# A change to a kernel

A Trainium2 kernel in Tile for eight cores. Each change is traced through the code before it is run; then its result is given, and at the end why.

## The inputs

From the reference program:

~~~python
kernel_name = 'mk_early_fusion_d1_tok_img256_r4_0d6dc0'
~~~

The reference program's inputs, by name, type and shape, before any split over the cores:

~~~text
x: bfloat16 [2, 64, 128, 64]
txt: bfloat16 [2, 128, 64]
L0_tok_W: bfloat16 [64, 1152]
L0_attn_W_qkv: bfloat16 [64, 192]
L0_attn_b_qkv: bfloat16 [192]
L0_attn_W_out: bfloat16 [64, 64]
L0_attn_b_out: bfloat16 [64]
L0_ffn_ln1_w: bfloat16 [64]
L0_ffn_ln2_w: bfloat16 [64]
L0_ffn_wq: bfloat16 [64, 64]
L0_ffn_wk: bfloat16 [32, 64]
L0_ffn_wv: bfloat16 [32, 64]
L0_ffn_wo: bfloat16 [64, 64]
L0_ffn_router_w: bfloat16 [8, 64]
L0_ffn_w1: bfloat16 [8, 170, 64]
L0_ffn_w2: bfloat16 [8, 64, 170]
L0_ffn_w3: bfloat16 [8, 170, 64]
~~~

## The kernel

This version passes the check below. Parts that the changes do not touch are left out, as marked.

~~~python
import numpy as np
import ml_dtypes
from concourse import mybir
import concourse.bass as bass
BF = mybir.dt.bfloat16
F32 = mybir.dt.float32
FR = mybir.dt.float32r
H16 = mybir.dt.float16
I32 = mybir.dt.int32
ET = mybir.EngineType
ALU = mybir.AluOpType
ACTF = mybir.ActivationFunctionType
AX = mybir.AxisListType
GROUPS = [list(range(8))]
NE, HID = 8, 170
ROUNDS = [[0, 2], [1, 3, 7], [4, 5, 6, 8]]
def input_shard_spec():
    return {}
def _width(kb):
    return 144 - 16 * kb
def _tables():
    bf = ml_dtypes.bfloat16
# ... lines 23 to 26 left out
    for a in range(7):
        for h in range(2):
            for p in range(8):
                t = 8 * h + p
                for f in range(9):
                    cb[a * 18 + f, h, p, a] = np.cos(2 * np.pi * f * t / 16) / 4
                    if 0 < f < 8:
                        cb[a * 18 + 9 + f, h, p, a] = -np.sin(2 * np.pi * f * t / 16) / 4
    k = np.cos(np.pi * np.arange(4) / 8)
    fac = 1 + np.arange(20000) / 20000
    v = (fac[:, None] * k / 4).astype(np.float32)
    fac = float(fac[np.argmin(np.abs(v.astype(np.float16).astype(np.float32) / v - 1).max(axis=1))])
    cb *= fac
    cs = cb[:, 1].sum(axis=1)
    t0 = np.concatenate([cb.reshape(128, 112), cs.reshape(128, 7)], axis=1).astype(np.float16)
    zs = np.zeros((128, 64), np.float32)
    for j in range(2):
        zs[32 * j + 16, 32 * j:32 * j + 32] = 1
    sv = np.zeros((128, 16), np.float32)
    for p in range(128):
        if p % 64 >= 48:
            sv[p, p % 64 - 48] = 1
    t1 = np.concatenate([ident, pm, pm, zs, sv], axis=1).astype(bf)
    gs = np.zeros((8, 4, 128), np.float32)
    for j in range(4):
        gs[2 * j + 1, j, 0:64] = 1
        gs[2 * j, j, 64:128] = 1
    t2 = gs.reshape(8, 512).astype(bf)
    k = np.arange(1152)
    kpos = (128 * (k // 128) + 16 * ((k % 16) // 2) + 2 * ((k % 128) // 16) + k % 2).astype(np.float32).reshape(1, 1152)
    pc = np.zeros((8, 128, 120), np.float32)
    inv = 1.0 / 10000.0 ** (np.arange(0, 16, 2, dtype=np.float32) / 16)
    for i in range(8):
        for t in range(3):
# ... lines 61 to 83 left out
PAIRS = [(0, 2), (4, 6), (1, 3), (5, 7)]
def kernel(tc, ins, outs):
    nc = tc.nc
    V, S, T, G, SY = nc.vector, nc.scalar, nc.tensor, nc.gpsimd, nc.sync
# ... lines 88 to 95 left out
    pid_s = SY.partition_id()
    pid_a = S.partition_id()
    pid_g = G.partition_id()
    MAN = {ET.PE, ET.Activation, ET.DVE}
    redo, redo2 = tc.alloc_semaphore("redo"), tc.alloc_semaphore("redo2")
    with tc.sbuf_pool(name="sb", bufs=1) as sb:
        def tile(name, shape, dt=BF):
            return sb.tile(shape, dt, name=name)
        EP5 = tile("EP5", [128, 1], F32)
        EP6 = tile("EP6", [128, 1], F32)
        EP11 = tile("EP11", [128, 1], F32)
        SHIFT = tile("SHIFT", [128, 1], F32)
        EP38 = tile("EP38", [128, 1], F32)
        Wn = tile("Wn", [126, 9, 64])
        Wl = tile("Wl", [18, 64])
        TB0 = tile("TB0", [128, 119], H16)
        TB1 = tile("TB1", [128, 336])
        GS = tile("GS", [8, 512])
        MK = tile("MK", [128, 9, 128], F32)
        PC = tile("PC", [128, 120], F32)
        X = tile("X", [128, 2, 16, 64])
        XL = tile("XL", [128, 2, 64])
        TX = tile("TX", [32, 64])
        Wqkv = tile("Wqkv", [64, 192])
        Wout = tile("Wout", [64, 64])
        BQ = tile("BQ", [128, 192])
        BV = tile("BV", [64, 1])
        BO = tile("BO", [64, 1])
        LN = tile("LN", [128, 2])
        WQ3 = tile("WQ3", [128, 64])
        WO = tile("WO", [64, 64])
        RW = tile("RW", [8, 64])
        WA = tile("WA", [128, 8, 2, 64])
        WB = tile("WB", [64, 8, 2, 64])
        W2 = tile("W2", [64, 8, 192])
        WS = tile("WS", [128, 2, 64])
        HT = tile("HT", [128, 3, 128], F32)
        QC = tile("QC", [64, 2, 32])
        YNC = tile("YNC", [64, 2, 2, 128], H16)
        RK = tile("RK", [128, 3, 2, 4, 16], H16)
        RQ = tile("RQ", [128, 3, 2, 2, 4, 16], H16)
        VA = tile("VA", [128, 2, 9, 96], FR)
        ONE = tile("ONE", [128, 1])
        WOP = tile("WOP", [64, 2, 2, 32])
        OUT = tile("OUT", [128, 128])
        OUTC = tile("OUTC", [16, 128])
        PL1 = tile("PL1", [64, 2, 66])
        IDR = tile("IDR", [128, 128], FR)
        IDH = tile("IDH", [128, 128], H16)
        IDF = tile("IDF", [128, 128], F32)
        IDD = tile("IDD", [128, 64], F32)
        ZS = tile("ZS", [64, 64], FR)
        KQ = tile("KQ", [128, 2], F32)
        RHS1 = tile("RHS1", [128, 320], F32)
        RHS2 = tile("RHS2", [64, 192], F32)
        CVO = tile("CVO", [64, 1], F32)
        BQF = tile("BQF", [128, 192], F32)
        WO2 = tile("WO2", [64, 2, 64])
        RWT = tile("RWT", [64, 8], F32)
        W13 = tile("W13", [128, 8, 192])
        W2A = tile("W2A", [128, 8, 64])
        W2B = tile("W2B", [128, 4, 64])
        with tc.manual_schedule(engines=MAN | {ET.SP}):
            G.memset(EP5[:], 1e-5)
            G.memset(EP6[:], 1e-6)
            G.memset(EP11[:], 1e-11)
            G.memset(SHIFT[:], -4.0)
            G.memset(EP38[:], 1.2e-38)
            W = ins["L0_tok_W"]
            x2 = x.rearrange("b c t v -> c b t v")
            SY.dma_start(out=Wn[:], in_=W[0:63, :].rearrange("(g a) (f c) -> (a f) g c", a=7, f=18))
            SY.dma_start(out=Wl[:], in_=W[63:64, :].rearrange("a (f c) -> (a f) c", f=18))
            S.dma_start(out=TB0[:], in_=t0_d[:, :])
            S.dma_start(out=PC[:], in_=pc_d[bass.ds(pid_a, 1), :, :].rearrange("a p f -> (a p) f"))
            SY.dma_start(out=X[0:64], in_=x2[:, :, bass.ds(pid_s * 16, 16), :])
            S.dma_start(out=X[64:128, :, 0:8, :], in_=x2[:, :, bass.ds(pid_a * 16 + 8, 8), :])
            halo = 16 * ((pid_g + 1) % 8)
            G.dma_start(out=X[64:128, :, 8:16, :], in_=x2[:, :, bass.ds(halo, 8), :])
            S.preload_act_table_set("natural_log_exp_and_others")
            SY.dma_start(out=TB1[:], in_=t1_d[:, :])
            G.dma_start(out=Wqkv[:], in_=ins["L0_attn_W_qkv"][:, :])
            tv = txt.rearrange("b (t i u) c -> b t i u c", i=8, u=2)
            SY.dma_start(out=TX[:], in_=tv[:, :, bass.ds(pid_s, 1), :, :].rearrange("b t i u c -> b t (i u) c"))
            SY.dma_start(out=XL[64:128], in_=x2[:, :, 127, :])
            G.dma_start(out=Wout[:], in_=ins["L0_attn_W_out"][:, :])
            G.dma_start(out=BQ[:], in_=ins["L0_attn_b_qkv"][:].unsqueeze(0).to_broadcast([128, 192]))
# ... lines 182 to 219 left out
            G.tensor_copy(PdF[:], Pd)
            G.memset(W2[:, :, 170:192], 0.0)
            G.dma_start(out=W2[:, :, 0:170], in_=ins["L0_ffn_w2"].rearrange("e c h -> c e h"))
            G.memset(RK[:], 0.0)
            G.memset(RQ[:], 0.0)
            G.memset(KQ[:], 0.0)
            G.memset(WOP[:], 0.0)
            G.tensor_copy(WOP[:, :, :, 0:16], WO[:].rearrange("p (g a d) -> p a g d", a=2, g=2))
            G.tensor_copy(ZS[:], TB1[0:64, 256:320])
            pp_cm = tc.psum_pool(name="p1", bufs=1)
            pp = pp_cm.__enter__()
            def pa(shape, dt=F32, tag="a", bufs=3):
                return pp.tile(shape, dt, tag=tag, bufs=bufs, name=tag)
            WP = pa([128, 8, 64])
            WSP = pa([128, 64])
            for h in range(2):
                for g in range(9):
# ... lines 237 to 241 left out
            WE = tile("WE", [128, 8, 2, 64])
            S.activation(WE[:, :, 0, :], WP[:], ACTF.Copy, scale=unscale)
            V.scalar_tensor_tensor(WE[:, 0:4, 1, :], in0=WP[:, 0:4], scalar=unscale, in1=WE[:, 0:4, 0, :], op0=ALU.mult, op1=ALU.subtract)
            V.scalar_tensor_tensor(WE[:, 4:8, 1, :], in0=WP[:, 4:8], scalar=unscale, in1=WE[:, 4:8, 0, :], op0=ALU.mult, op1=ALU.subtract)
# ... lines 246 to 248 left out
            HP = [pa([128, 128]), pa([128, 128])]
            def tokens(n, p0, p1):
                for p in range(p0, p1):
                    T.matmul(HP[n][:], lhsT=WE[:, p].rearrange("q a o -> q (a o)"), rhs=X[:, :, 8 * n + p, :], start=p == 0, stop=n == 0 and p == 7)
# ... lines 253 to 268 left out
            TXP = pa([64, 32], BF, tag="w", bufs=2)
# ... lines 270 to 285 left out
            PS1 = [pp.tile([128, 320], F32, tag="tri", bufs=3, name="PS1") for t in range(3)]
# ... lines 287 to 298 left out
            lnf = tile("lnf", [128, 2], F32)
# ... lines 300 to 303 left out
            WQT = tile("WQT", [64, 128], F32)
# ... lines 305 to 310 left out
            T.matmul(w_ps5[:], lhsT=PdF[:, 0:64], rhs=WQT[:], start=True, stop=True)
            S.copy(RHS2[:, 0:128], w_ps5[:])
            G.tensor_copy(RHS2[:, 128:192], RHS1[0:64, 256:320])
            for b in range(1):
                wo_ps = pa([64, 2, 64], BF, tag="w", bufs=2)
                for a in range(2):
                    T.transpose(wo_ps[:, a, :], WOP[:, a].rearrange("p g d -> p (g d)"), id64)
                S.copy(WO2[:], wo_ps[:])
            rw_ps = pa([64, 8], BF, tag="w", bufs=2)
            T.transpose(rw_ps[:], RW[:], ident[0:8, 0:8])
            S.activation(RWT[:], rw_ps[:], ACTF.Copy, scale=lnf[0:64, 1:2])
            def expert_weights(e2):
                wp = pa([128, 2, 192], BF, tag="w", bufs=2)
                for k in range(2):
                    e = 2 * e2 + k
                    T.transpose(wp[:, k, 0:128], WA[:, e].rearrange("p a c -> p (a c)"), ident)
                    T.transpose(wp[:, k, 128:192], WB[:, e].rearrange("p a c -> p (a c)"), id64)
                S.activation(W13[:, 2 * e2:2 * e2 + 2, :], wp[:], ACTF.Copy, scale=lnf[:, 1:2])
            expert_weights(0)
            QKV = tile("QKV", [128, 3, 192], H16)
            S2t = tile("S2t", [128, 3, 2, 64])
# ... lines 332 to 336 left out
            rk4 = tile("rk4", [128, 5], F32)
            V.tensor_scalar(rk4[:, 0:3], sums[:, :, 1], 1e-7, None, op0=ALU.add)
            V.reciprocal(rk4[:, 0:3], rk4[:, 0:3])
            V.tensor_tensor(rk4[:, 3:5], rk4[:, 2:3].to_broadcast([128, 2]), PC[:, 114:116], op=ALU.mult)
# ... lines 341 to 347 left out
            BB = tile("BB", [128, 3, 64], F32)
# ... lines 349 to 352 left out
            KV = [KVa, KVb]
# ... lines 354 to 359 left out
            for t in range(2):
                for b in range(2):
                    sl = slice(64 * b, 64 * b + 64)
                    T.matmul(KV[b][:, 64:65], lhsT=K2s[sl, t, :], rhs=ONE[sl], start=False, stop=False, skip_group_check=True)
            for b in range(2):
                T.matmul(KV[b][:, 64:65], lhsT=K2s[0:32, 2 + b, :], rhs=ONE[0:32], start=False, stop=True, skip_group_check=True)
            V.tensor_copy(PL1[:, 0, 0:65], KVa[:, 0:65])
            S.copy(PL1[:, 1, 0:65], KVb[:, 0:65])
            EV1 = tile("EV1", [64, 8, 132])
            with tc.collective(replica_groups=GROUPS, shared_outs=[EV1[:]], sems=1) as cc:
                (s1,) = cc.sems
                n = cc.remote_dma_broadcast_einops(EV1[:], PL1[:].rearrange("p a f -> p (a f)"), remote_sem=s1, repeat="R p f -> S p R f")
                cc.wait_inc(s1, n, acquire=[EV1[:]])
            expert_weights(1)
            H1P = [pa([64, 160]), pa([64, 128])]
            h1 = [H1P[0][:, 0:128], H1P[1][:], H1P[0][:, 128:160]]
            for t in range(3):
                m = 128 if t < 2 else 32
                T.matmul(h1[t], lhsT=IDD[:], rhs=HT[:, t, 0:m], start=t < 2, stop=False, skip_group_check=True)
                T.matmul(h1[t], lhsT=BB[:, t, :], rhs=IDF[:, 0:m], start=False, stop=False, skip_group_check=True)
            for t in range(3):
                V.scalar_tensor_tensor(S2t[:, t, 0, :], in0=QKV[:, t, 0:64], scalar=1.0, in1=QKV[:, t, 0:64], op0=ALU.mult, op1=ALU.mult, accum_out=sums[:, t, 0:1])
            q4s = tile("q4s", [128, 3], F32)
            den = tile("den", [128, 3], F32)
            for t in range(3):
                S.activation(sqj[:], S2t[:, t, 0, :], ACTF.Square, accum_out=q4s[:, t:t + 1])
            V.tensor_scalar(den[:], sums[:, :, 0], 1e-7, 1e-12, op0=ALU.add, op1=ALU.mult)
            S.activation(q4s[:], q4s[:], ACTF.Ln, bias=EP38[:])
            S.activation(q4s[:], q4s[:], ACTF.Exp, scale=0.5)
            V.tensor_tensor(den[:], q4s[:], den[:], op=ALU.max)
            V.reciprocal(den[:], den[:])
            Q2 = tile("Q2", [128, 3, 64])
            V.tensor_tensor(Q2[:], S2t[:, :, 0, :], den[:].unsqueeze(2).to_broadcast([128, 3, 64]), op=ALU.mult)
            QTP = pa([64, 3, 128], BF)
            for t in range(3):
                T.transpose(QTP[:, t, :], Q2[:, t, :], ident)
            Q2T = tile("Q2T", [64, 3, 128])
            S.copy(Q2T[:], QTP[:])
            for b in range(2):
                S.copy(QC[:, b, 16 * b:16 * b + 16], QTP[:, 2, 16 * b:16 * b + 16])
            M2P = pa([64, 2, 64], tag="w", bufs=2)
            for b in range(2):
                for r in range(8):
# ... lines 403 to 422 left out
            PS2 = [pp.tile([128, 192], F32, tag="tri", bufs=3, name="PS2") for t in range(3)]
            for t in range(3):
                T.matmul(PS2[t][:], lhsT=H1T[:, t, :], rhs=RHS2[:], start=True, stop=True)
            var2 = tile("var2", [128, 3], F32)
            r2 = tile("r2", [128, 3], F32)
            sc = tile("sc", [128, 3], F32)
            for t in range(3):
                S.activation(sqj[:], PS2[t][:, 128:192], ACTF.Square, accum_out=var2[:, t:t + 1])
            S.activation(sc[:], var2[:], ACTF.Ln, bias=EP11[:], scale=1.000001)
            S.activation(sc[:], sc[:], ACTF.Exp, scale=-0.5)
            rot = tile("rot", [128, 3, 6, 2, 2, 8], F32)
            ra = tile("ra", [128, 3, 6, 2, 8], F32)
            for t in range(3):
                V.tensor_tensor(rot[:, t].rearrange("p h s u d -> p h s (u d)"), PS2[t][:, 0:96].rearrange("p (h d) -> p h d", h=6).unsqueeze(2).to_broadcast([128, 6, 2, 16]),
                                PC[:, 32 * t:32 * t + 32].rearrange("p (s d) -> p s d", s=2).unsqueeze(1).to_broadcast([128, 6, 2, 16]), op=ALU.mult)
            for h0, h1_ in ((4, 6), (0, 4)):
# ... lines 439 to 452 left out
            KTP = [pa([128, 160], H16), pa([128, 128], H16)]
# ... lines 454 to 457 left out
            PL2 = tile("PL2", [128, 2, 144], H16)
            def by_query(dst, n):
                return dst[:, :, 0:128].rearrange("p b (v n) -> p n b v", n=2)[:, n]
            def by_batch(src):
                return src.rearrange("p (b v) -> p b v", b=2)
            V.tensor_copy(by_query(PL2, 0), by_batch(KTP[0][:, 0:128]))
# ... lines 464 to 474 left out
            V.tensor_copy(RQv[:, :, :, 0, :], qf[:])
            S.copy(RQv[:, :, :, 1, :], qf[:])
            V.tensor_tensor(RQv[:, :, :, 2, :], qf[:], RQv[:, :, :, 0, :], op=ALU.subtract)
            V.tensor_reduce(n2[:, 0:6], kq2[:, 0:6, :], axis=AX.X, op=ALU.add)
            G.tensor_tensor(kq2[:, 6:18, :], qf[:].rearrange("p t h d -> p (t h) d"), qf[:].rearrange("p t h d -> p (t h) d"), op=ALU.mult)
            V.tensor_reduce(KQ[:, 0:1], n2[:, 0:6], axis=AX.X, op=ALU.max)
            QT = tile("QT", [128, 2, 2, 144], H16)
            RQf = RQ[:].rearrange("p t a g u d -> p t a (g u d)")
            QP = [pa([128, 320], H16), pa([128, 256], H16)]
            for a in range(2):
# ... lines 485 to 487 left out
            for a in range(2):
                V.tensor_copy(by_query(QT[:, :, a, :], 0), by_batch(QP[0][:, 128 * a:128 * a + 128]))
                S.copy(by_query(QT[:, :, a, :], 1), by_batch(QP[1][:, 128 * a:128 * a + 128]))
                V.tensor_copy(QT[:, :, a, 128:144], by_batch(QP[0][:, 256 + 32 * a:288 + 32 * a]))
            S.activation(r2[:], var2[:], ACTF.Ln, bias=EP5[:])
            S.activation(r2[:], r2[:], ACTF.Exp, scale=-0.5)
            EVK = tile("EVK", [128, 8], F32)
            with tc.collective(replica_groups=GROUPS, shared_outs=[EVK[:]], sems=1) as cc:
                (s4,) = cc.sems
                n = cc.remote_dma_broadcast_einops(EVK[:].unsqueeze(2), KQ[:, 0:1], remote_sem=s4, repeat="R p f -> S p R f")
                cc.wait_inc(s4, n, acquire=[EVK[:]])
            hc2 = tile("hc2", [128, 3, 64], F32)
            for t in range(3):
                S.copy(hc2[:, t, :], PS2[t][:, 128:192])
            expert_weights(2)
            expert_weights(3)
            gx = tile("gx", [128, 3, 64], F32)
            w2p = pa([128, 8, 64], BF, tag="w", bufs=2)
            for e in range(8):
                T.transpose(w2p[:, e, :], W2[:, e, 0:128], id64)
            S.copy(W2A[:], w2p[:])
            w2q = pa([128, 4, 64], BF, tag="w", bufs=2)
            for j, (ea, eb) in enumerate(PAIRS):
                T.transpose(w2q[0:64, j, :], W2[:, ea, 128:192], id64)
                T.transpose(w2q[64:128, j, :], W2[:, eb, 128:192], id64)
            S.copy(W2B[:], w2q[:])
            pp_cm.__exit__(None, None, None)
            pp_cm = tc.psum_pool(name="p2", bufs=1)
            pp = pp_cm.__enter__()
            G.memset(VA[:, 0].bitcast(F32), 0.0)
            G.memset(VA[:, 1].bitcast(F32), 0.0)
            G.memset(VA[:, :, :, 16:17].bitcast(F32), 1.0)
            G.memset(VA[:, :, :, 80:81].bitcast(F32), 1.0)
            G.memset(YNC[:], 0.0)
            G.dma_start(out=MK[:].rearrange("p k f -> p (k f)"), in_=kp_d[:, :].to_broadcast([128, 1152]))
            KT = tile("KT", [128, 2, 9, 128], H16)
            def kt_copy(eng, b, k0, k1):
                (eng.copy if eng is S else eng.tensor_copy)(
                    KT[:, b, k0:k1, :].rearrange("p k (r u) -> p k r u", u=16),
                    EV2[:, :, 144 * b + 16 * k0:144 * b + 16 * k1].rearrange("p r (k u) -> p k r u", u=16))
            kt_copy(V, 0, 0, 3)
            kt_copy(S, 0, 3, 6)
            kt_copy(V, 0, 6, 9)
            kt_copy(G, 1, 0, 5)
            kt_copy(G, 1, 5, 9)
            YP = [pp.tile([64, 2, 144], F32, name="YP%d" % b) for b in range(2)]
            SP_, PT, OFF = {}, {}, {}
            def scores(b, rd):
                sp = pp.tile([128, 2, 512], F32, name="sp", tag="sp", bufs=2)
                off, offs = 0, []
                for kb in ROUNDS[rd]:
                    w = _width(kb)
                    for g in range(2):
                        T.matmul(sp[:, g, off:off + 2 * w], lhsT=KT[64 * g:64 * g + 64, b, kb, :],
                                 rhs=QT[64 * g:64 * g + 64, b, :, 16 * kb:144], start=True, stop=True)
                    offs.append(off)
                    off += 2 * w
                SP_[b, rd], OFF[b, rd] = sp, (offs, off)
            def probs(b, rd):
                offs, used = OFF[b, rd]
                pt = sb.tile([128, 2, 512], FR, name="pt", tag="pt", bufs=3)
                S.activation(pt[:, :, 0:used], SP_[b, rd][:, :, 0:used], ACTF.Exp, bias=SHIFT[:])
                for kb, o in zip(ROUNDS[rd], offs):
                    blk = pt[:, :, o:o + 2 * _width(kb)].rearrange("p g (a q) -> p g a q", a=2)[:, :, :, 0:16]
                    V.tensor_tensor(blk, blk, PC[:, 98:114].unsqueeze(1).unsqueeze(1).to_broadcast([128, 2, 2, 16]), op=ALU.mult)
                PT[b, rd] = pt
            def values(b):
                vp = [pp.tile([128, 9, 16], F32, name="vp%d" % g, tag="m", bufs=2) for g in range(2)]
                for kb in range(9):
                    for g in range(2):
                        sl = slice(64 * g, 64 * g + 64)
                        T.matmul(vp[g][:, kb, :], lhsT=KT[sl, b, kb, :], rhs=TB1[sl, 320:336], start=True, stop=True)
                for g in range(2):
                    V.tensor_copy(VA[:, b, :, 64 * g:64 * g + 16], vp[g][:])
            def outputs(b, rd):
                for kb, o in zip(ROUNDS[rd], OFF[b, rd][0]):
                    w = _width(kb)
                    for g in (1, 0):
                        T.matmul(YP[b][0:64 if g else 32, :, 16 * kb:144], lhsT=VA[:, b, kb, 32 * g:32 + 64 * g], rhs=PT[b, rd][:, g, o:o + 2 * w],
                                 start=(kb, g) == (0, 1), stop=(kb, g) == (8, 0), skip_group_check=True)
            YN = tile("YN", [64, 2, 2, 144], H16)
            YS = tile("YS", [64, 2, 2, 144], FR)
            ZR = tile("ZR", [64, 2, 2, 144], F32)
            def normalise(b):
                zp = [pp.tile([64, 144], F32, name="zp%d" % a, tag="m", bufs=2) for a in range(2)]
                for a in range(2):
                    V.tensor_copy(YS[:, b, a, :], YP[b][:, a, :])
                    T.matmul(zp[a][:], lhsT=ZS[:], rhs=YS[:, b, a, :], start=True, stop=True)
                    S.activation(ZR[:, b, a, :], zp[a][:], ACTF.Ln)
                for a in range(2):
                    S.activation(ZR[:, b, a, :], ZR[:, b, a, :], ACTF.Exp, scale=-1.0)
                    V.tensor_tensor(YN[:, b, a, :], YS[:, b, a, :], ZR[:, b, a, :], op=ALU.mult)
            KQ2 = tile("KQ2", [128, 2], F32)
            kqm = tile("kqm", [1, 2], F32)
            safe = tile("safe", [1, 1], I32)
# ... lines 583 to 585 left out
            values(0)
            for k in range(6):
                probs(*order[k])
                if k == 0:
                    for t in range(3):
                        V.tensor_scalar(gx[:, t, :], hc2[:, t, :], r2[:, t:t + 1], 8.0, op0=ALU.mult, op1=ALU.mult)
                if k + 2 < 6:
                    scores(*order[k + 2])
                if k == 1:
                    V.tensor_reduce(n2[:, 6:18], kq2[:, 6:18, :], axis=AX.X, op=ALU.add)
                    V.tensor_reduce(KQ2[:, 1:2], n2[:, 6:18], axis=AX.X, op=ALU.max)
                    V.tensor_reduce(KQ2[:, 0:1], EVK[:], axis=AX.X, op=ALU.max)
                if k == 2:
                    values(1)
                    kqt = pp.tile([1, 2, 128], F32, name="kqt", tag="m", bufs=2)
                    for u in range(2):
                        T.matmul(kqt[:, u, :], lhsT=KQ2[:, u:u + 1], rhs=IDF[:], start=True, stop=True)
                    V.tensor_reduce(kqm[:], kqt[:], axis=AX.X, op=ALU.max)
                    V.tensor_tensor(kqm[:, 0:1], kqm[:, 0:1], kqm[:, 1:2], op=ALU.mult)
                    V.tensor_scalar(safe[:], kqm[:, 0:1], SAFE2, None, op0=ALU.is_le)
                if k == 5:
                    normalise(0)
                outputs(*order[k])
                if k == 4:
                    is_safe = nc.values_load(safe[:], min_val=0, max_val=1)
            s8 = pp.tile([128, 2, 512], F32, name="s8", tag="sp", bufs=2)
            s8v = s8[:].rearrange("p a (k f) -> p (a k) f", f=128)
            s1_ = pp.tile([128, 288], F32, name="s1_", tag="m", bufs=2)
            MKC = tile("MKC", [16, 9, 128], F32)
            junk = tile("junk", [128, 8, 128], F32)
            RM = [tile("RM0", [128, 2, 4, 2], F32), tile("RMC", [16, 2, 4, 2], F32)]
            NM = [tile("NM0", [128, 2, 4], F32), tile("NMC", [16, 2, 4], F32)]
            NMT = tile("NMT", [4, 2, 144], F32)
            NB = tile("NB", [128, 2, 2, 2, 144], F32)
            ptr = tile("ptr", [128, 2, 512], FR)
            count = [0]
            def do(eng, method, *args, wait=True, **kw):
                if count[0] and wait:
                    eng.wait_ge(redo, count[0])
                getattr(eng, method)(*args, **kw).then_inc(redo, 1)
                count[0] += 1
            count2 = [0]
            def do2(eng, method, *args, wait=True, **kw):
                if count2[0] and wait:
                    eng.wait_ge(redo2, count2[0])
                getattr(eng, method)(*args, **kw).then_inc(redo2, 1)
                count2[0] += 1
            with tc.If(is_safe < 1):
                with tc.tile_critical(name="rowmax"):
# ... lines 635 to 637 left out
                    for b in range(2):
                        for g in range(2):
                            sl = slice(64 * g, 64 * g + 64)
                            for a in range(2):
                                for u, (q0, m, mk) in enumerate(((0, 128, MK), (128, 16, MKC))):
                                    for h in range(2):
                                        do(T, "matmul", s8[0:m, h, :], lhsT=QT[sl, b, a, q0:q0 + m], rhs=KT[sl, b, 4 * h:4 * h + 4, :], start=True, stop=True, wait=h == 0)
                                    do(T, "matmul", s1_[0:m, 0:128], lhsT=QT[sl, b, a, q0:q0 + m], rhs=KT[sl, b, 8, :], start=True, stop=True, wait=False)
                                    do(V, "tensor_tensor_reduce", junk[0:m], s8v[0:m], mk[0:m, 0:8, :], 1.0, -3.0e38, ALU.add, ALU.max, RM[u][:, a, 2 * b + g, 0:1])
                                    do(V, "tensor_tensor_reduce", junk[0:m, 0, :], s1_[0:m, 0:128], mk[0:m, 8, :], 1.0, -3.0e38, ALU.add, ALU.max, RM[u][:, a, 2 * b + g, 1:2])
# ... lines 648 to 657 left out
            with tc.If(is_safe < 1):
                with tc.tile_critical(name="redo"):
                    for b, rd in order:
                        offs, used = OFF[b, rd]
                        for k, (kb, o) in enumerate(zip(ROUNDS[rd], offs)):
                            w = _width(kb)
                            for g in range(2):
                                do2(T, "matmul", s8[:, g, o:o + 2 * w], lhsT=KT[64 * g:64 * g + 64, b, kb, :],
                                    rhs=QT[64 * g:64 * g + 64, b, :, 16 * kb:144], start=True, stop=True, wait=k == 0 and g == 0)
                        for kb, o in zip(ROUNDS[rd], offs):
                            sv = s8[:, :, o:o + 2 * _width(kb)].rearrange("p g (a q) -> p g a q", a=2)
# ... lines 669 to 674 left out
                        for k, (kb, o) in enumerate(zip(ROUNDS[rd], offs)):
                            w = _width(kb)
                            for g in (1, 0):
                                do2(T, "matmul", YP[b][0:64 if g else 32, :, 16 * kb:144], lhsT=VA[:, b, kb, 32 * g:32 + 64 * g], rhs=ptr[:, g, o:o + 2 * w],
                                    start=(kb, g) == (0, 1), stop=(kb, g) == (8, 0), skip_group_check=True, wait=k == 0 and g == 1)
                    s2v = s1_[0:64, :].rearrange("p (a q) -> p a q", a=2)
                    do2(V, "tensor_copy", YS[:, 0], YP[0][:])
                    do2(T, "matmul", s2v, lhsT=ZS[:], rhs=YS[:, 0], start=True, stop=True)
                    do2(S, "activation", ZR[:, 0], s2v, ACTF.Ln)
                    do2(S, "activation", ZR[:, 0], ZR[:, 0], ACTF.Exp, scale=-1.0)
                    do2(V, "tensor_tensor", YN[:, 0], YS[:, 0], ZR[:, 0], op=ALU.mult)
            normalise(1)
            for b in range(2):
                V.tensor_copy(YNC[:, b, :, 16 * b:16 * b + 16], YN[:, b, :, 128:144])
            op_ = pp.tile([128, 3, 64], F32, name="op_", tag="m", bufs=2)
            for n in range(2):
                for b in range(2):
                    for a in range(2):
                        T.matmul(op_[64 * b:64 * b + 64, n, :], lhsT=YN[:, b, a, n:128:2], rhs=WO2[:, a, :], start=a == 0, stop=a == 1, skip_group_check=True)
            for b in range(2):
                for a in range(2):
                    T.matmul(op_[:, 2, :], lhsT=YNC[:, b, a, :], rhs=WO2[:, a, :], start=(a, b) == (0, 0), stop=(a, b) == (1, 1), skip_group_check=True)
            xr = tile("xr", [128, 3, 64], F32)
            V.tensor_tensor(xr[:], op_[:], gx[:], op=ALU.add)
            pp_cm.__exit__(None, None, None)
            pp_cm = tc.psum_pool(name="p3", bufs=1)
# ... lines 701 to 711 left out
            acc = pp.tile([128, 4, 64], F32, name="acc")
# ... lines 713 to 716 left out
            ftp = [pp.tile([64, 160], F32, name="ftp0", tag="a", bufs=3), pp.tile([64, 128], F32, name="ftp1", tag="a", bufs=3)]
# ... lines 718 to 723 left out
            FTR = tile("FTR", [64, 3, 128], F32)
# ... lines 725 to 734 left out
            LP = pp.tile([128, 3, 8], F32, name="LP", tag="a", bufs=3)
# ... lines 736 to 740 left out
            E = tile("E", [128, 3, 8], F32)
            EM = tile("EM", [128, 3, 8], F32)
# ... lines 743 to 754 left out
            GF = tile("GF", [128, 4, 288])
            WGT = tile("WGT", [8, 288])
            def parts_of(c):
                kind, idx = chunks[c]
                return [(idx, 0, 128)] if kind == "A" else [(PAIRS[idx][0], 0, 64), (PAIRS[idx][1], 64, 64)]
            SIL, HPS = {}, {}
            def up(c):
                hp = pp.tile([128, 2, 512], F32, name="hp", tag="hp", bufs=2)
                for u in range(2):
                    lo = 0 if chunks[c + u][0] == "A" else 128
                    for e, q0, m in parts_of(c + u):
                        bb = 0 if e % 2 == 0 else 64
                        T.matmul(hp[q0:q0 + m, u, 0:288], lhsT=W13[bb:bb + 64, e, lo:lo + m], rhs=FT2[bb:bb + 64, :], start=True, stop=True)
                sil = sb.tile([128, 2, 288], BF, name="sil", tag="sil", bufs=3)
                S.activation(sil[:], hp[:, :, 0:288], ACTF.Silu)
                SIL[c], SIL[c + 1] = sil[:, 0, :], sil[:, 1, :]
            def gate(j):
                gp = pp.tile([128, 288], F32, name="gp", tag="a", bufs=3)
                T.matmul(gp[:], lhsT=GS[:, 128 * j:128 * j + 128], rhs=WGT[:], start=True, stop=True)
                V.tensor_tensor(GF[:, j, :], FT2[:], gp[:], op=ALU.mult)
            H3, HH = {}, {}
            def lin(c):
                h3s = [pp.tile([128, 288], F32, name="h3", tag="a", bufs=3) for u in range(2)]
# ... lines 778 to 786 left out
                for u in range(2):
                    hh = sb.tile([128, 288], BF, name="hh", tag="hh", bufs=4)
                    V.tensor_tensor(hh[:], SIL[c + u], h3s[u][:], op=ALU.mult)
                    HH[c + u] = hh
            def down(c):
                kind, idx = chunks[c]
                w2 = W2A[:, idx, :] if kind == "A" else W2B[:, idx, :]
                hh = HH[c]
                for t in range(2):
                    T.matmul(acc[:, t, :], lhsT=hh[:, 128 * t:128 * t + 128], rhs=w2, start=False, stop=c == 11, skip_group_check=True)
                for u in range(2):
                    T.matmul(acc[0:16, 2 + u, :], lhsT=hh[:, 256 + u:288:2], rhs=w2, start=False, stop=c == 11, skip_group_check=True)
            up(0)
            up(2)
            wgp = pp.tile([8, 288], BF, name="wgp", tag="a", bufs=3)
# ... lines 802 to 822 left out
            EVC = tile("EVC", [16, 8, 128])
# ... lines 824 to 834 left out
~~~

## The check

Each version is built for the chip and then run in the instruction-level simulator with its race detector on. The run must end, and the outputs must be finite and agree with the reference within bounds. A version can fail by a data race, a semaphore race, a deadlock, NaN or inf, wrong values, a read of memory that it has not written, or a refusal by the build. The simulator fills memory that was never written with NaN and refuses most reads of bytes that still belong to an earlier tile. Tile gives a tile its slot at its first write; tiles of one tag take their slots in the order in which the code first writes them, while other ready work may be reordered; a deadlock over slots is found when the kernel is built.

## Change 1, to the kernel above

~~~diff
--- before.py
+++ after.py
@@ -104,8 +104,10 @@
         EP5 = tile("EP5", [128, 1], F32)
         EP6 = tile("EP6", [128, 1], F32)
         EP11 = tile("EP11", [128, 1], F32)
+        LN8 = tile("LN8", [128, 1], F32)
         SHIFT = tile("SHIFT", [128, 1], F32)
         EP38 = tile("EP38", [128, 1], F32)
+        FZ = tile("FZ", [128, 512])
         Wn = tile("Wn", [126, 9, 64])
         Wl = tile("Wl", [18, 64])
         TB0 = tile("TB0", [128, 119], H16)
@@ -156,22 +158,24 @@
         W2A = tile("W2A", [128, 8, 64])
         W2B = tile("W2B", [128, 4, 64])
         with tc.manual_schedule(engines=MAN | {ET.SP}):
+            V.memset(FZ[:], 0.0)
             G.memset(EP5[:], 1e-5)
             G.memset(EP6[:], 1e-6)
             G.memset(EP11[:], 1e-11)
             G.memset(SHIFT[:], -4.0)
+            G.memset(LN8[:], float(np.log(8.0)))
             G.memset(EP38[:], 1.2e-38)
             W = ins["L0_tok_W"]
             x2 = x.rearrange("b c t v -> c b t v")
             SY.dma_start(out=Wn[:], in_=W[0:63, :].rearrange("(g a) (f c) -> (a f) g c", a=7, f=18))
             SY.dma_start(out=Wl[:], in_=W[63:64, :].rearrange("a (f c) -> (a f) c", f=18))
             S.dma_start(out=TB0[:], in_=t0_d[:, :])
+            S.preload_act_table_set("natural_log_exp_and_others")
             S.dma_start(out=PC[:], in_=pc_d[bass.ds(pid_a, 1), :, :].rearrange("a p f -> (a p) f"))
             SY.dma_start(out=X[0:64], in_=x2[:, :, bass.ds(pid_s * 16, 16), :])
-            S.dma_start(out=X[64:128, :, 0:8, :], in_=x2[:, :, bass.ds(pid_a * 16 + 8, 8), :])
+            SY.dma_start(out=X[64:128, :, 0:8, :], in_=x2[:, :, bass.ds(pid_s * 16 + 8, 8), :])
             halo = 16 * ((pid_g + 1) % 8)
             G.dma_start(out=X[64:128, :, 8:16, :], in_=x2[:, :, bass.ds(halo, 8), :])
-            S.preload_act_table_set("natural_log_exp_and_others")
             SY.dma_start(out=TB1[:], in_=t1_d[:, :])
             G.dma_start(out=Wqkv[:], in_=ins["L0_attn_W_qkv"][:, :])
             tv = txt.rearrange("b (t i u) c -> b t i u c", i=8, u=2)
@@ -228,8 +232,13 @@
             G.tensor_copy(ZS[:], TB1[0:64, 256:320])
             pp_cm = tc.psum_pool(name="p1", bufs=1)
             pp = pp_cm.__enter__()
-            def pa(shape, dt=F32, tag="a", bufs=3):
+            def pa(shape, dt=F32, tag="a", bufs=2):
                 return pp.tile(shape, dt, tag=tag, bufs=bufs, name=tag)
+            wtile = [pp.tile([128, 512], F32, tag="warm", bufs=1, name="warm")]
+            def warm(*cols):
+                for n in cols:
+                    T.matmul(wtile[0][:, 0:n], lhsT=FZ[:, 0:128], rhs=FZ[:, 0:n], start=True, stop=True, skip_group_check=True)
+            warm(512, 512, 512)
             WP = pa([128, 8, 64])
             WSP = pa([128, 64])
             for h in range(2):
@@ -319,13 +328,16 @@
             rw_ps = pa([64, 8], BF, tag="w", bufs=2)
             T.transpose(rw_ps[:], RW[:], ident[0:8, 0:8])
             S.activation(RWT[:], rw_ps[:], ACTF.Copy, scale=lnf[0:64, 1:2])
-            def expert_weights(e2):
+            def expert_weights(e2, eng=None):
                 wp = pa([128, 2, 192], BF, tag="w", bufs=2)
                 for k in range(2):
                     e = 2 * e2 + k
                     T.transpose(wp[:, k, 0:128], WA[:, e].rearrange("p a c -> p (a c)"), ident)
                     T.transpose(wp[:, k, 128:192], WB[:, e].rearrange("p a c -> p (a c)"), id64)
-                S.activation(W13[:, 2 * e2:2 * e2 + 2, :], wp[:], ACTF.Copy, scale=lnf[:, 1:2])
+                if eng is V:
+                    V.tensor_scalar(W13[:, 2 * e2:2 * e2 + 2, :], wp[:], lnf[:, 1:2], None, op0=ALU.mult)
+                else:
+                    S.activation(W13[:, 2 * e2:2 * e2 + 2, :], wp[:], ACTF.Copy, scale=lnf[:, 1:2])
             expert_weights(0)
             QKV = tile("QKV", [128, 3, 192], H16)
             S2t = tile("S2t", [128, 3, 2, 64])
@@ -370,7 +382,6 @@
                 (s1,) = cc.sems
                 n = cc.remote_dma_broadcast_einops(EV1[:], PL1[:].rearrange("p a f -> p (a f)"), remote_sem=s1, repeat="R p f -> S p R f")
                 cc.wait_inc(s1, n, acquire=[EV1[:]])
-            expert_weights(1)
             H1P = [pa([64, 160]), pa([64, 128])]
             h1 = [H1P[0][:, 0:128], H1P[1][:], H1P[0][:, 128:160]]
             for t in range(3):
@@ -379,6 +390,9 @@
                 T.matmul(h1[t], lhsT=BB[:, t, :], rhs=IDF[:, 0:m], start=False, stop=False, skip_group_check=True)
             for t in range(3):
                 V.scalar_tensor_tensor(S2t[:, t, 0, :], in0=QKV[:, t, 0:64], scalar=1.0, in1=QKV[:, t, 0:64], op0=ALU.mult, op1=ALU.mult, accum_out=sums[:, t, 0:1])
+            expert_weights(1, V)
+            expert_weights(2, V)
+            expert_weights(3, V)
             q4s = tile("q4s", [128, 3], F32)
             den = tile("den", [128, 3], F32)
             for t in range(3):
@@ -390,7 +404,7 @@
             V.reciprocal(den[:], den[:])
             Q2 = tile("Q2", [128, 3, 64])
             V.tensor_tensor(Q2[:], S2t[:, :, 0, :], den[:].unsqueeze(2).to_broadcast([128, 3, 64]), op=ALU.mult)
-            QTP = pa([64, 3, 128], BF)
+            QTP = pa([64, 3, 128], BF, tag="w")
             for t in range(3):
                 T.transpose(QTP[:, t, :], Q2[:, t, :], ident)
             Q2T = tile("Q2T", [64, 3, 128])
@@ -430,6 +444,9 @@
                 S.activation(sqj[:], PS2[t][:, 128:192], ACTF.Square, accum_out=var2[:, t:t + 1])
             S.activation(sc[:], var2[:], ACTF.Ln, bias=EP11[:], scale=1.000001)
             S.activation(sc[:], sc[:], ACTF.Exp, scale=-0.5)
+            S.activation(r2[:], var2[:], ACTF.Ln, bias=EP5[:])
+            S.activation(r2[:], r2[:], ACTF.Exp, scale=-0.5, bias=LN8[:])
+            gx = tile("gx", [128, 3, 64], F32)
             rot = tile("rot", [128, 3, 6, 2, 2, 8], F32)
             ra = tile("ra", [128, 3, 6, 2, 8], F32)
             for t in range(3):
@@ -478,6 +495,15 @@
             V.tensor_reduce(n2[:, 0:6], kq2[:, 0:6, :], axis=AX.X, op=ALU.add)
             G.tensor_tensor(kq2[:, 6:18, :], qf[:].rearrange("p t h d -> p (t h) d"), qf[:].rearrange("p t h d -> p (t h) d"), op=ALU.mult)
             V.tensor_reduce(KQ[:, 0:1], n2[:, 0:6], axis=AX.X, op=ALU.max)
+            w2p = pa([128, 8, 64], BF, tag="w", bufs=2)
+            for e in range(8):
+                T.transpose(w2p[:, e, :], W2[:, e, 0:128], id64)
+            S.copy(W2A[:], w2p[:])
+            w2q = pa([128, 4, 64], BF, tag="w", bufs=2)
+            for j, (ea, eb) in enumerate(PAIRS):
+                T.transpose(w2q[0:64, j, :], W2[:, ea, 128:192], id64)
+                T.transpose(w2q[64:128, j, :], W2[:, eb, 128:192], id64)
+            S.copy(W2B[:], w2q[:])
             QT = tile("QT", [128, 2, 2, 144], H16)
             RQf = RQ[:].rearrange("p t a g u d -> p t a (g u d)")
             QP = [pa([128, 320], H16), pa([128, 256], H16)]
@@ -489,28 +515,13 @@
                 V.tensor_copy(by_query(QT[:, :, a, :], 0), by_batch(QP[0][:, 128 * a:128 * a + 128]))
                 S.copy(by_query(QT[:, :, a, :], 1), by_batch(QP[1][:, 128 * a:128 * a + 128]))
                 V.tensor_copy(QT[:, :, a, 128:144], by_batch(QP[0][:, 256 + 32 * a:288 + 32 * a]))
-            S.activation(r2[:], var2[:], ACTF.Ln, bias=EP5[:])
-            S.activation(r2[:], r2[:], ACTF.Exp, scale=-0.5)
             EVK = tile("EVK", [128, 8], F32)
             with tc.collective(replica_groups=GROUPS, shared_outs=[EVK[:]], sems=1) as cc:
                 (s4,) = cc.sems
                 n = cc.remote_dma_broadcast_einops(EVK[:].unsqueeze(2), KQ[:, 0:1], remote_sem=s4, repeat="R p f -> S p R f")
                 cc.wait_inc(s4, n, acquire=[EVK[:]])
-            hc2 = tile("hc2", [128, 3, 64], F32)
-            for t in range(3):
-                S.copy(hc2[:, t, :], PS2[t][:, 128:192])
-            expert_weights(2)
-            expert_weights(3)
-            gx = tile("gx", [128, 3, 64], F32)
-            w2p = pa([128, 8, 64], BF, tag="w", bufs=2)
-            for e in range(8):
-                T.transpose(w2p[:, e, :], W2[:, e, 0:128], id64)
-            S.copy(W2A[:], w2p[:])
-            w2q = pa([128, 4, 64], BF, tag="w", bufs=2)
-            for j, (ea, eb) in enumerate(PAIRS):
-                T.transpose(w2q[0:64, j, :], W2[:, ea, 128:192], id64)
-                T.transpose(w2q[64:128, j, :], W2[:, eb, 128:192], id64)
-            S.copy(W2B[:], w2q[:])
+            for t in range(3):
+                S.activation(gx[:, t, :], PS2[t][:, 128:192], ACTF.Copy, scale=r2[:, t:t + 1])
             pp_cm.__exit__(None, None, None)
             pp_cm = tc.psum_pool(name="p2", bufs=1)
             pp = pp_cm.__enter__()
@@ -530,6 +541,7 @@
             kt_copy(V, 0, 6, 9)
             kt_copy(G, 1, 0, 5)
             kt_copy(G, 1, 5, 9)
+            wtile[0] = pp.tile([128, 512], F32, tag="warm", bufs=1, name="warm")
             YP = [pp.tile([64, 2, 144], F32, name="YP%d" % b) for b in range(2)]
             SP_, PT, OFF = {}, {}, {}
             def scores(b, rd):
@@ -552,13 +564,12 @@
                     V.tensor_tensor(blk, blk, PC[:, 98:114].unsqueeze(1).unsqueeze(1).to_broadcast([128, 2, 2, 16]), op=ALU.mult)
                 PT[b, rd] = pt
             def values(b):
-                vp = [pp.tile([128, 9, 16], F32, name="vp%d" % g, tag="m", bufs=2) for g in range(2)]
+                vp = pp.tile([128, 2, 9, 16], F32, name="vp", tag="m", bufs=1)
                 for kb in range(9):
                     for g in range(2):
                         sl = slice(64 * g, 64 * g + 64)
-                        T.matmul(vp[g][:, kb, :], lhsT=KT[sl, b, kb, :], rhs=TB1[sl, 320:336], start=True, stop=True)
-                for g in range(2):
-                    V.tensor_copy(VA[:, b, :, 64 * g:64 * g + 16], vp[g][:])
+                        T.matmul(vp[:, g, kb, :], lhsT=KT[sl, b, kb, :], rhs=TB1[sl, 320:336], start=True, stop=True)
+                V.tensor_copy(VA[:, b].rearrange("p k (g c) -> p g k c", c=16)[:, 0::4], vp[:])
             def outputs(b, rd):
                 for kb, o in zip(ROUNDS[rd], OFF[b, rd][0]):
                     w = _width(kb)
@@ -569,11 +580,12 @@
             YS = tile("YS", [64, 2, 2, 144], FR)
             ZR = tile("ZR", [64, 2, 2, 144], F32)
             def normalise(b):
-                zp = [pp.tile([64, 144], F32, name="zp%d" % a, tag="m", bufs=2) for a in range(2)]
+                zpt = pp.tile([64, 2, 144], F32, name="zp", tag="m", bufs=1)
+                zp = [zpt[:, a, :] for a in range(2)]
                 for a in range(2):
                     V.tensor_copy(YS[:, b, a, :], YP[b][:, a, :])
-                    T.matmul(zp[a][:], lhsT=ZS[:], rhs=YS[:, b, a, :], start=True, stop=True)
-                    S.activation(ZR[:, b, a, :], zp[a][:], ACTF.Ln)
+                    T.matmul(zp[a], lhsT=ZS[:], rhs=YS[:, b, a, :], start=True, stop=True)
+                    S.activation(ZR[:, b, a, :], zp[a], ACTF.Ln)
                 for a in range(2):
                     S.activation(ZR[:, b, a, :], ZR[:, b, a, :], ACTF.Exp, scale=-1.0)
                     V.tensor_tensor(YN[:, b, a, :], YS[:, b, a, :], ZR[:, b, a, :], op=ALU.mult)
@@ -586,31 +598,30 @@
             values(0)
             for k in range(6):
                 probs(*order[k])
-                if k == 0:
-                    for t in range(3):
-                        V.tensor_scalar(gx[:, t, :], hc2[:, t, :], r2[:, t:t + 1], 8.0, op0=ALU.mult, op1=ALU.mult)
                 if k + 2 < 6:
                     scores(*order[k + 2])
                 if k == 1:
                     V.tensor_reduce(n2[:, 6:18], kq2[:, 6:18, :], axis=AX.X, op=ALU.add)
                     V.tensor_reduce(KQ2[:, 1:2], n2[:, 6:18], axis=AX.X, op=ALU.max)
                     V.tensor_reduce(KQ2[:, 0:1], EVK[:], axis=AX.X, op=ALU.max)
-                if k == 2:
+                if k == 1:
                     values(1)
-                    kqt = pp.tile([1, 2, 128], F32, name="kqt", tag="m", bufs=2)
-                    for u in range(2):
-                        T.matmul(kqt[:, u, :], lhsT=KQ2[:, u:u + 1], rhs=IDF[:], start=True, stop=True)
+                if k == 3:
                     V.tensor_reduce(kqm[:], kqt[:], axis=AX.X, op=ALU.max)
                     V.tensor_tensor(kqm[:, 0:1], kqm[:, 0:1], kqm[:, 1:2], op=ALU.mult)
                     V.tensor_scalar(safe[:], kqm[:, 0:1], SAFE2, None, op0=ALU.is_le)
                 if k == 5:
                     normalise(0)
                 outputs(*order[k])
+                if k == 2:
+                    kqt = pp.tile([1, 2, 128], F32, name="kqt", tag="m", bufs=1)
+                    for u in range(2):
+                        T.matmul(kqt[:, u, :], lhsT=KQ2[:, u:u + 1], rhs=IDF[:], start=True, stop=True)
                 if k == 4:
                     is_safe = nc.values_load(safe[:], min_val=0, max_val=1)
             s8 = pp.tile([128, 2, 512], F32, name="s8", tag="sp", bufs=2)
             s8v = s8[:].rearrange("p a (k f) -> p (a k) f", f=128)
-            s1_ = pp.tile([128, 288], F32, name="s1_", tag="m", bufs=2)
+            s1_ = pp.tile([128, 288], F32, name="s1_", tag="m", bufs=1)
             MKC = tile("MKC", [16, 9, 128], F32)
             junk = tile("junk", [128, 8, 128], F32)
             RM = [tile("RM0", [128, 2, 4, 2], F32), tile("RMC", [16, 2, 4, 2], F32)]
@@ -686,7 +697,7 @@
             normalise(1)
             for b in range(2):
                 V.tensor_copy(YNC[:, b, :, 16 * b:16 * b + 16], YN[:, b, :, 128:144])
-            op_ = pp.tile([128, 3, 64], F32, name="op_", tag="m", bufs=2)
+            op_ = pp.tile([128, 3, 64], F32, name="op_", tag="m", bufs=1)
             for n in range(2):
                 for b in range(2):
                     for a in range(2):
~~~

### Trace

1. Hunks in order.
 - New SBUF tiles LN8 and FZ, two memsets, the table preload earlier, and one X load moved from the Activation queue to SP.
 - p1: tag "a" goes from 3 to 2 slots; new tag "warm" with three matmuls.
 - `expert_weights` gains a Vector branch; calls 1 to 3 move behind the S2t loop.
 - QTP goes from tag "a" to "w"; r2 is computed early with bias LN8; the W2A and W2B transposes move before QP; hc2 goes, and gx is written from PS2.
 - p2: a "warm" tile; tag "m" goes from 2 slots to 1; `vp` becomes one tile for both g; `zp` becomes one tile; kqt is written after `outputs` at k=2 and read at k=3; s1_ and op_ follow to one slot.

2. New operands. FZ is bf16 [128,512], 1024 bytes per partition, written by `V.memset(FZ[:], 0.0)` before `warm(512, 512, 512)`. LN8 is written by GpSimd before the Exp that takes it as bias. hc2 gave back 768 bytes, so growth is near 300 bytes, small. A warm matmul writes [128,512] F32 = 2048 bytes, exactly one bank, from bf16 operands with start and stop set. Nothing reads the result.

3. Moved loads. `SY.dma_start(out=X[64:128, :, 0:8, :]` uses `pid_s * 16 + 8`, an SP register on the SP queue, at the address that pid_a gave. The destination is disjoint from `X[0:64]` and from the halo load. No byte loses its writer.

4. p1 banks: before, 3 + 2 + 3 = 8; after, "a" 2 + "w" 2 + "tri" 3 + "warm" 1 = 8. Does "a" with two slots block? WP and WSP take both; the HP pair follows after WE has read WP (WSP's reader lies in lines 246 to 248, left out). H1P takes two slots; QTP, formerly the third, is now in "w". KTP takes two, then QP two, after the copies into PL2. No printed line needs three at once. KVa and KVb are allocated in lines left out, so nothing is claimed for them.

5. "w" order: wp(1), wp(2), wp(3), QTP, M2P. wp(3) reuses wp(1)'s slot after the Vector scale of wp(1), which waits on transposes already ahead in the PE queue. QTP takes wp(2)'s slot, and M2P takes wp(3)'s. Vector reads PSUM bf16 with an fp32 pointer scalar `lnf[:, 1:2]` and writes SBUF, which is legal. The w2p and w2q pair is likewise read by `S.copy` straight behind the transposes. No cycle is visible.

6. gx: formerly hc2 · r2 · 8. Now r2 = exp(-0.5·ln(var2+1e-5) + ln 8) = 8/sqrt(var2+1e-5), and gx = PS2 · r2. The product is the same. PS2 has three "tri" slots and is read before p1's `__exit__`. The values agree.

7. p2 banks: YP0 and YP1 2, sp 2×2 = 4, "m" 1, "warm" 1: 8. The second warm tile has no call to `warm` in the printed lines; with no first write it takes no slot.

8. "m" with one slot: values(0) vp, values(1) vp at k=1, kqt after outputs(2), zpt at k=5, s1_, zpt, op_. The reader of kqt is the k=3 `V.tensor_reduce(kqm[:], kqt[:]...`, ahead of normalise(0) in program order. KQ2 is filled at k=1. `values_load` at k=4 follows safe at k=3. The single slot advances each time.

9. The VA copy: `VA[:, b]` is [128,9,96]; with c=16, g runs over 6, and `[:, 0::4]` picks 0 and 4, columns 0:16 and 64:80. The old columns were 64·g to 64·g+16, the same. The shape [128,2,9,16] matches vp. The ones columns 16 and 80 stay untouched.

10. vp's size: 2·9·16·4 = 1152 bytes, one bank. Formerly vp0 and vp1 were separate tiles in two "m" slots, hence two banks. The loop now runs: kb=0, g=0: lhsT `KT[0:64, b, 0, :]` into `vp[:, 0, 0, :]`, bytes 0 to 63; kb=0, g=1: lhsT `KT[64:128, b, 0, :]` into `vp[:, 1, 0, :]`, bytes 576 to 639; kb=4 gives bytes 256 and 832; kb=8, g=1 gives bytes 1088 to 1151. Does sharing lose data? Each matmul has start and stop set, and first_mm clears only bits, so the numbers would survive the clearing.

11. Is sharing the bank safe in time? Contraction rows 0:64 and 64:128 place the two matmuls on different row tiles of the array, both with M=128, so both write all 128 partitions of this bank. The Trainium skill's PSUM page says that different row tiles cannot access the same bank at the same time and that software must synchronise them; it measured collisions, with 1004 at four or more columns. Here N=16.

12. Does anything order them? Both are on the PE queue with no wait between them: KT and TB1 are long ready and vp's slot is already held. The TensorE page says matmuls on distinct row groups run concurrently, starting about 4 ns apart; completion in program order does not keep their writes apart. Tile's same-bank serialisation acts between two engines; for two TensorE instructions it gives queue order only, and row tiles are its stated exception. Nothing closes this.

13. Does the same pattern stand elsewhere? `scores` puts g in separate banks, `sp[:, g, ...]` at 2048 bytes each. The printed K=64 KV matmuls use KVa for b=0 and KVb for b=1. `up` uses PAIRS of equal parity, so each bank of hp sees one `bb`. The surrounding code keeps row tiles apart; the new vp does not.

14. normalise: zp[0] and zp[1] share a bank, both from rows 0:64 of ZS. The Ln read of a=0 against the matmul of a=1 is between two engines, so Tile serialises it. It costs only time.

15. Weighing: slots, bytes and arithmetic hold on the printed lines. The one open fault is vp, met first in `values(0)` and repeated on every kb: adjacent row-tile matmuls into one bank without an ordering. The forecast is a PSUM bank conflict reported as a data race.

Verdict before the run: it fails with a data race (chance of passing: 9 in 100).

### Result

The version failed with a data race.

~~~text
concourse.bass_interp.WorkerRaceCondition: Worker process crashed during simulation: 1 (exit code 1), 2 (exit code 1), 3 (exit code 1), 4 (exit code 1), 5 (exit code 1), 6 (exit code 1), 7 (exit code 1), 8 (exit code 1)
Worker 1 raised bass_rust.PsumBankConflict: PSUM bank conflict (core 0): PE WRITE(vp_632) and the earlier PE WRITE(vp_632) both use PSUM bank 7, partitions 0-31, and nothing orders them: the earlier instruction is PE instruction #310 and engine PE is only synchronized with PE instructions through #288. PSUM collision: two Tensor Engine matmuls from different row tiles (stationary operands at SBUF partitions 0 and 64, tiling mode 64x128) write the same PSUM bank quadrant (partitions 0-127 and 0-127) without ordering. The PE array runs different row tiles of one tiling mode concurrently; on trn2 [cut]
Prior Instruction I-633 :  PE Matmult out=[dt.float32@vp_632_set:[[288, 128], [1, 16]]] in=[dt.bfloat16@TB1_113_set+320:[[336, 64], [1, 16]], dt.float16@KT_605_set:[[2304, 64], [1, 128]]] start_tensor_calc=True stop_tensor_calc=True tile_size=(64, 128) tile_position=(0, 0) ldweights=False  layer=timed_kernel
Current Instruction I-634 :  PE Matmult out=[dt.float32@vp_632_set+144:[[288, 128], [1, 16]]] in=[dt.bfloat16@TB1_113_set+21824:[[336, 64], [1, 16]], dt.float16@KT_605_set+147456:[[2304, 64], [1, 128]]] start_tensor_calc=True stop_tensor_calc=True tile_size=(64, 128) tile_position=(64, 0) ldweights=False  layer=timed_kernel
Prior Instruction Traceback:
File "kernel.py", line 598, in kernel
values(0)
File "kernel.py", line 571, in values
T.matmul(vp[:, g, kb, :], lhsT=KT[sl, b, kb, :], rhs=TB1[sl, 320:336], start=True, stop=True)
~~~

## Trying a fix

Steps 10 to 12 found it: I-633 and I-634 are the g=0 and g=1 matmuls of kb=0, row tiles (0, 0) and (64, 0), both writing vp_632 in bank 7. The message is cut after "on trn2". One contraction over all 128 rows keeps one bank.

~~~diff
--- before.py
+++ after.py
@@ -148,4 +148,5 @@
         IDD = tile("IDD", [128, 64], F32)
         ZS = tile("ZS", [64, 64], FR)
+        SVB = tile("SVB", [128, 32])
         KQ = tile("KQ", [128, 2], F32)
         RHS1 = tile("RHS1", [128, 320], F32)
@@ -231,4 +232,8 @@
             G.tensor_copy(WOP[:, :, :, 0:16], WO[:].rearrange("p (g a d) -> p a g d", a=2, g=2))
             G.tensor_copy(ZS[:], TB1[0:64, 256:320])
+            G.memset(SVB[0:64, 16:32], 0.0)
+            G.memset(SVB[64:128, 0:16], 0.0)
+            G.tensor_copy(SVB[0:64, 0:16], TB1[0:64, 320:336])
+            G.tensor_copy(SVB[64:128, 16:32], TB1[64:128, 320:336])
             pp_cm = tc.psum_pool(name="p1", bufs=1)
             pp = pp_cm.__enter__()
@@ -567,7 +572,5 @@
                 vp = pp.tile([128, 2, 9, 16], F32, name="vp", tag="m", bufs=1)
                 for kb in range(9):
-                    for g in range(2):
-                        sl = slice(64 * g, 64 * g + 64)
-                        T.matmul(vp[:, g, kb, :], lhsT=KT[sl, b, kb, :], rhs=TB1[sl, 320:336], start=True, stop=True)
+                    T.matmul(vp[:, :, kb, :], lhsT=KT[:, b, kb, :], rhs=SVB[:], start=True, stop=True)
                 V.tensor_copy(VA[:, b].rearrange("p k (g c) -> p g k c", c=16)[:, 0::4], vp[:])
             def outputs(b, rd):
~~~

SVB is block diagonal, so each matmul gives g=0 from rows 0:64 and g=1 from rows 64:128, as before, using one full-height row tile. The cross terms multiply finite KT values by zero. PSUM stays at eight banks; SBUF grows by 64 bytes per partition. The two-run output resembles the YP writes. The build already passed with these slots, but a later fault may have been hidden, since the run stopped in values(0). Chance of passing: 86 in 100.

The patched version passed the check.

The pass confirms that with one full-height matmul per kb nothing else in the check fails; the patched version was not run on a chip. The patch cures the fault by removing the second row tile; it puts no wait between the matmuls, which now read `SVB` and so depend on the GpSimd writes that fill it. It keeps the one-slot `vp` and the change's VA copy. No printed place needs the same mend. The hunks were not tested one by one.

## Why change 1 failed

The deciding rule stands in the message and in the Trainium skill's PSUM page: different row tiles may not write one bank at the same time, and software must order them. Before the change, `vp` was a list of two tiles in two "m" slots, so each row tile had its own bank. A chip would be harmed: the skill measured error 1004 for such writes at four or more columns per matmul, and here there are 16.

The trace in hindsight. Step 11 decided it and step 12 found nothing that orders the writes; both hold. Step 10's byte figures recount correctly: 576 for g=1, 1088 to 1151 for the last write. Step 13 is incomplete, and its closing sentence, that the surrounding code keeps row tiles apart, is too wide. `KVb` is written from rows 64:128 by the K=64 matmuls and then from rows 0:32 by a K=32 matmul, which is another tiling mode; the message speaks of row tiles of one tiling mode. In the `rowmax` block both row tiles write `s8` and `s1_`, with waits on `redo` between them. The patched version leaves both places as they were and passes. Steps 3 to 9 and 14 found no fault, and the patched version, which keeps those edits, passed. Step 4 set aside the allocations of KVa and KVb, which are left out. The trace named no second fault, and the run of the patched version showed none.

To carry over. When two PSUM tiles are merged into one bank, check the start partitions of the stationary operands of the matmuls that write it. Operands of less than full height that start at different row tiles of one tiling mode, such as halves at 0 and 64, may not write the same 32-partition quadrant of the bank unless something more than the PE queue's order, such as a wait, keeps the writes apart.
